# A change to a kernel

A Trainium2 kernel in raw Bass for eight cores. Each change is traced through the code before it is run; then its result is given, and at the end why.

## The inputs

From the reference program:

~~~python
kernel_name = 'mk_macaron_d2_jaxref_r4_1ac6cd'
~~~

The reference program's inputs, by name, type and shape, before any split over the cores:

~~~text
L0_attn_x: float32 [2, 2048, 256]
L0_attn_norm1_w: float32 [256]
L0_attn_norm2_w: float32 [256]
L0_attn_in_proj_w: float32 [1280, 256]
L0_attn_out_proj_w: float32 [256, 256]
L0_attn_fc_w: float32 [1024, 256]
L0_attn_proj_w: float32 [256, 1024]
L0_ffn_gamma: float32 [256]
L0_ffn_beta: float32 [256]
L0_ffn_w_q: float32 [2048, 256]
L0_ffn_keys: float32 [8, 64, 2, 128]
L0_ffn_key_in: float32 [4096, 256]
L0_ffn_key_out: float32 [4096, 256]
L1_attn_wq: float32 [16, 256, 16]
L1_attn_bq: float32 [16, 1, 16]
L1_attn_wk: float32 [16, 256, 16]
L1_attn_bk: float32 [16, 1, 16]
L1_attn_wv: float32 [16, 256, 16]
L1_attn_bv: float32 [16, 1, 16]
L1_attn_wo: float32 [256, 256]
L1_attn_bo: float32 [256]
L1_ffn_gate_W: float32 [256, 8]
L1_ffn_gate_b: float32 [8]
L1_ffn_expert_W: float32 [8, 256, 256]
L1_ffn_expert_b: float32 [8, 256]
~~~

## The kernel

This version passes the check below. Parts that the changes do not touch are left out, as marked.

~~~python
from contextlib import ExitStack
import numpy as np
import concourse.bass as bass
from concourse import mybir
F32 = mybir.dt.float32
F16 = mybir.dt.float16
BF16 = mybir.dt.bfloat16
U32 = mybir.dt.uint32
U16 = mybir.dt.uint16
ALU = mybir.AluOpType
ACT = mybir.ActivationFunctionType
AX_X = mybir.AxisListType.X
P = 128
D = 256
DH = D // P
LN_EPS = 1e-5
def wait_count(eng, sem, count):
    if count > 0:
        eng.wait_ge(sem, count)
# ... lines 20 to 38 left out
    def sem(self, name):
        self.sems.append(self.nc.alloc_semaphore(name=f"{self.name}_{name}"))
        return self.sems[-1]
# ... lines 42 to 53 left out
def row_statistics(c, st, NT, mean, rstd, var_eps=None, x=None, x_in=None):
# ... lines 55 to 84 left out
    def root(act):
        act.wait_ge(var_ready, 1)
        act.activation(w[0][:], w[1][:], ACT.Sqrt).then_inc(root_ready, 1)
# ... lines 88 to 97 left out
def peer_ffn(nc, name, x, st, ident, ident16, NALL, NT, w, yT_dram, keys_dram, x_in=None):
    gamma, beta, w_q, keysT, key_inT, key_out = w
    H, K, NK, KD = 8, 8, 64, 128
    NE = NK * NK
    NJ = NE // P
    JG = 4
# ... lines 104 to 107 left out
    NB = 4
    MQ = P // 2 // NB
    WS = 4096.0
    KS = 64.0
# ... lines 112 to 115 left out
    with Chip(nc, name) as c:
# ... lines 117 to 134 left out
        with Chip(nc, name + "a") as a:
# ... lines 136 to 155 left out
            w_in, gb_in = a.sem("w_in"), a.sem("gb_in")
# ... lines 157 to 176 left out
            def loads(sp):
# ... lines 178 to 180 left out
                sp.dma_start(wq[:], w_q.rearrange("(r k) d -> k r d", k=KD)).then_inc(w_in, 16)
                sp.dma_start(kT[:], keysT).then_inc(w_in, 16)
# ... lines 183 to 185 left out
            with nc.Block() as block:
# ... lines 187 to 274 left out
                def _(pe):
# ... lines 276 to 283 left out
                    def fold(n):
                        hd, half = n // 2, n % 2
                        if n == 0:
                            pe.wait_ge(w_in, 32)
# ... lines 288 to 307 left out
                def _(act):
# ... lines 309 to 324 left out
                    for n, pairs in enumerate(FOLDS):
                        pairs_of(act, FOLDS[n - 1] if n else 2, pairs, yT_pair)
                        act.wait_ge(folded, n + 1)
                        act.activation(wc[:, n // 2, (n % 2) * 512:(n % 2 + 1) * 512], psW[:, n % 2, :],
                                       ACT.Copy).then_inc(fold_copied, 1)
                    pairs_of(act, FOLDS[-1], PAIRS, yT_pair)
                    act.wait_ge(var_ready, 1)
                    act.activation(rt[:], rv[:], ACT.Sqrt).then_inc(root_ready, 1)
# ... lines 333 to 341 left out
        with Chip(nc, name + "b") as b:
# ... lines 343 to 387 left out
            consts = b.sem("consts")
# ... lines 389 to 403 left out
            def before(t, g, back):
                return divmod(NG * t + g - back, NG)
            with nc.Block() as block:
                @block.gpsimd
                def _(pool):
                    pool.iota(iota8[:], [[1, K], [0, 2 * HK]], base=0, channel_multiplier=0)
                    pool.iota(iota128[:], [[1, P]], base=0, channel_multiplier=0,
                              allow_small_or_imprecise_dtypes=True).then_inc(consts, 1)
                    def step(t, i, k=None):
                        for g in range(NG):
                            for i in splits(t, g):
                                pool.wait_ge(out_high, i + 1)
                                pool.tensor_tensor(piece_of(keyout, 1, i), G[:, i % RING, :], piece_of(keyout, 0, i),
                                                   ALU.subtract).then_inc(out_low, 1)
# ... lines 418 to 442 left out
                def _(pe):
                    PASSES = ((0, 0), (0, 1), (1, 0))
                    def experts(t, g, k, i):
# ... lines 446 to 450 left out
                        for j in range(JG):
                            for h in range(DH):
                                at = h * NE + (g * JG + j) * P
# ... lines 454 to 458 left out
                    def subtract(t, g):
# ... lines 460 to 529 left out
                def _(act):
                    def split_high(t, g):
                        for i in splits(t, g):
                            act.wait_ge(out_in[i % RING], 16 * (i // RING + 1))
                            act.activation(piece_of(keyout, 0, i), G[:, i % RING, :], ACT.Copy, scale=KS)
                            act.activation(G[:, i % RING, :], G[:, i % RING, :], ACT.Copy, scale=KS).then_inc(out_high, 1)
                    def high(t, g):
                        act.wait_ge(prod_ready, NG * t + g + 1)
                        wait_count(act, prod_used, NG * t + g - RING + 1)
                        act.activation(GP[:, g % RING, 0, :], bank(t, g), ACT.Copy).then_inc(high_ready, 1)
                    def low(t, g):
                        act.wait_ge(rest_ready, NG * t + g + 1)
                        act.activation(GP[:, g % RING, 1, :], bank(t, g), ACT.Copy).then_inc(parts_ready, 1)
                    def step(t, i, k=None):
                        k = t % 2 if k is None else k
                        u = t + LEAD
                        for g in range(NG):
# ... lines 547 to 568 left out
                            if g == 3 and has(t + 3):
# ... lines 570 to 572 left out
                                act.activation(turned[:, H:2 * H, :], topi[:, H:2 * H, :], ACT.Copy).then_inc(topf_ready, 1)
                            if g % 2 == 1 and has(t + 1):
# ... lines 575 to 579 left out
                                act.activation(dst, src, ACT.Copy, scale=PS / WS).then_inc(A_ready, 1)
                            if g == 6 and has(t + 3):
                                act.wait_ge(expo_ready, t + 4)
                                act.activation(ex[:], expo[:], ACT.Exp, scale=1 / KS).then_inc(ex_ready, 1)
                            if g in (4, 6) and has(u):
# ... lines 585 to 587 left out
                                act.activation(sim[:, half * 512:(half + 1) * 512], psS[:], ACT.Copy).then_inc(sim_copied, 1)
# ... lines 589 to 593 left out
                def _(dve):
# ... lines 595 to 602 left out
                    def factors(u, h, stage, k):
# ... lines 604 to 606 left out
                        def count(width):
# ... lines 608 to 623 left out
                    def picks(u, g):
# ... lines 625 to 640 left out
                        elif g == 3:
                            dve.drain()
                            dve.tensor_tensor(expo[:], best[:], best[:, 0:1, :].broadcast_to([P, K, H]),
                                              ALU.subtract).then_inc(expo_ready, 1)
# ... lines 645 to 716 left out
                    dve.wait_ge(consts, 1)
# ... lines 718 to 721 left out
def moe_ffn(nc, name, x, st, ident, NT, w, tokens=None, x_stored=None):
# ... lines 723 to 725 left out
    KS = 512.0
# ... lines 727 to 730 left out
    with Chip(nc, name) as c:
# ... lines 732 to 759 left out
        w_in, consts = c.sem("w_in"), c.sem("consts")
        y_ready, turned, turn_copied = c.sem("y_ready"), c.sem("turned"), c.sem("turn_copied")
        w_high, w_split, parts_ready = c.sem("w_high"), c.sem("w_split"), c.sem("parts_ready")
# ... lines 763 to 780 left out
        def loads(sp):
            sp.dma_start(gw[:], gate_w.rearrange("(h p) e -> p h e", p=P)).then_inc(w_in, 16)
            sp.dma_start(gb[:], gate_b.rearrange("(e a) -> e a", a=1)).then_inc(w_in, 16)
            sp.dma_start(eb[:], expert_b).then_inc(w_in, 16)
            for h in range(DH):
                sp.dma_start(ew[:, h, :].rearrange("p (e f) -> p e f", e=E),
                             expert_w.rearrange("e (h p) f -> h p e f", p=P)[h]).then_inc(w_in, 16)
        _, statistics, root = row_statistics(c, st, NT, mean, rstd)
        with nc.Block() as block:
            @block.gpsimd
            def _(pool):
                pool.iota(iota[:], [[1, E]], base=0, channel_multiplier=0).then_inc(consts, 1)
                def step(n, k):
                    for half in range(2 if has(n + 1) else 0):
                        pool.wait_ge(turn_copied, turns_before(n + 1) + half + 1)
                        tiles = slice(2 * half, 2 * half + 2)
                        pool.tensor_tensor(yTp[:, 1 - k, 1, tiles, :, :], yT[:, 1 - k, tiles, :, :],
                                           yTp[:, 1 - k, 0, tiles, :, :], ALU.subtract).then_inc(parts_ready, 1)
# ... lines 799 to 811 left out
            def _(pe):
# ... lines 813 to 827 left out
                def bias(n, half):
# ... lines 829 to 834 left out
                def logits(n, k):
                    if n == 0:
                        pe.wait_ge(w_in, 16 * (3 + DH))
# ... lines 838 to 879 left out
            def _(act):
# ... lines 881 to 892 left out
                def step(n, k):
# ... lines 894 to 896 left out
                    if n == -1:
                        act.wait_ge(w_in, 16 * (3 + DH))
                        for h in range(DH):
                            act.activation(ewp[:, 0, h, :], ew[:, h, :], ACT.Copy, scale=KS).then_inc(w_high, 1)
                    if has(n):
                        copy_comb(n)
                    if has(n + 1):
                        act.wait_ge(gate_done, n + 2)
                        wait_count(act, logits_done, n + 1)
                        act.activation(lgT[:], psL[0:E, :], ACT.Identity, bias=gb[:]).then_inc(gate_copied, 1)
# ... lines 907 to 910 left out
            def _(dve):
                statistics(dve)
                def normalise(n):
                    wait_count(dve, turned, turns_before(n - 1) + 2 if n > 0 else 0)
                    for a in range(GT):
                        t = GT * n + a
                        ins = dve.tensor_scalar(y[:, a, :], tile_of(x, t), mean[:, one(t)], rstd[:, one(t)],
                                                ALU.subtract, ALU.mult)
                    ins.then_inc(y_ready, 1)
# ... lines 920 to 978 left out
                dve.wait_ge(consts, 1)
                def step(n, k):
                    if n == -1:
                        normalise(0)
                        for h in range(DH):
                            dve.wait_ge(w_high, h + 1)
                            dve.scalar_tensor_tensor(out=ewp[:, 1, h, :], in0=ew[:, h, :], scalar=KS, in1=ewp[:, 0, h, :],
                                                     op0=ALU.mult, op1=ALU.subtract).then_inc(w_split, 1)
                        dve.tensor_scalar(eb[:], eb[:], KS, None, ALU.mult).then_inc(w_split, 1)
                    for u in range(DUOS):
# ... lines 989 to 994 left out
                        if u == 3 and has(n + 2):
                            normalise(n + 2)
# ... lines 997 to 1013 left out
def recurrent_block(nc, name, x, st, ident, NT, SEQ, w):
    norm1, norm2, in_projT, out_projT, fcT, projT = w
# ... lines 1016 to 1018 left out
    SEG = GT * P
    NS = NT // GT
    PARTS = 5
    F = fcT.shape[2]
    MF = F // P
    KS = 512.0
# ... lines 1025 to 1027 left out
    with Chip(nc, name) as c:
        mean, rstd, var_eps = c.sb("mean", [P, NT]), c.sb("rstd", [P, NT]), c.sb("var_eps", [P, NT])
        hid = c.sb("hid", [P, MF, SEG])
        odd = c.sb("odd", [P, PARTS * DH * SEG])
        assert MF * D == DH * F and 2 * DH * F <= MF * SEG and D <= SEG
        flat_hid = hid[:].rearrange("p m n -> p (m n)")
        wi = odd[:, 0:DH * PARTS * D].rearrange("p (h n) -> p h n", h=DH)
        wf = flat_hid[:, 0:DH * F].rearrange("p (h n) -> p h n", h=DH)
        wp = flat_hid[:, DH * F:2 * DH * F].rearrange("p (m n) -> p m n", m=MF)
        wo = c.sb("wo", [P, DH, D])
        wip = c.sb("wip", [P, 2, DH, PARTS * D], F16)
        wfp = c.sb("wfp", [P, 2, DH, F], F16)
        wpp = c.sb("wpp", [P, 2, MF, D], F16)
        n1, n2 = c.sb("n1", [P, DH]), c.sb("n2", [P, DH])
        scale1 = c.sb("scale1", [P, NT])
        t1, t2, t3 = c.sb("t1", [P, NT]), c.sb("t2", [P, NT]), c.sb("t3", [P, NT])
        heads = c.sb("heads", [P, P])
        goes_on = c.sb("goes_on", [P, NS])
        two_bias, q_eps, r_eps = c.sb("two_bias", [P, 1]), c.sb("q_eps", [P, 1]), c.sb("r_eps", [P, 1])
# ... lines 1047 to 1052 left out
        qq, rq = seg("qq"), seg("rq")
# ... lines 1054 to 1059 left out
        h2T = c.sb("h2T", [P, DH, SEG])
        h2p = c.sb("h2p", [P, 2, DH, SEG], F16)
        hidp = c.sb("hidp", [P, 2, MF, SEG], F16)
        PR = 3
        psR = c.ps("psR", [P, PR, 512])
# ... lines 1065 to 1072 stand in the diff
            c.sem(n) for n in ("qq_ready", "mixed_ready", "attn_done", "x1_ready", "ms_ready", "root2_ready", "h2_ready"))
        mlp_done, mlp_added = c.sem("mlp_done"), c.sem("mlp_added")
        w_scaled, w_high, hid_high, h1_parts, h2_parts, hid_parts = (
            c.sem(n) for n in ("w_scaled", "w_high", "hid_high", "h1_parts", "h2_parts", "hid_parts"))
        TILES_P = PARTS * DH
        def runs(n):
            return 0 <= n < NS
        def run(eng, step):
            for n in range(-2, NS + 2):
# ... lines 1082 to 1101 stand in the diff
            sp.dma_start(wp, projT).then_inc(w_in, 16)
        _, statistics, root = row_statistics(c, st, NT, mean, rstd, var_eps)
        with nc.Block() as block:
            @block.gpsimd
            def _(pool):
                pool.memset(heads[:], 1.0 / HD).then_inc(consts, 1)
                pool.memset(goes_on[:], 1.0).then_inc(consts, 1)
# ... lines 1109 to 1111 left out
                pool.memset(q_eps[:], QEPS)
                pool.memset(r_eps[:], 1e-6)
                pool.wait_ge(consts, 2)
                hv = heads[:].rearrange("p (h d) -> p h d", d=HD)
                pool.affine_select(out=hv, in_=hv, compare_op=ALU.is_ge, fill=0.0, base=0,
                                   pattern=[[-HD, P // HD], [0, HD]], channel_multiplier=1).then_inc(consts, 1)
                pool.memset(goes_on[:].rearrange("p (b s) -> p b s", s=SEQ // SEG)[:, :, 0:1], 0.0)
                pool.wait_ge(consts, 3)
                pool.affine_select(out=hv, in_=hv, compare_op=ALU.is_ge, fill=0.0, base=HD - 1,
                                   pattern=[[HD, P // HD], [0, HD]], channel_multiplier=-1).then_inc(consts, 1)
                def low_turned(src, parts, base, done):
                    for half in range(2):
                        cols = slice(2 * half * P, 2 * (half + 1) * P)
                        pool.wait_ge(turn_copied, base + half + 1)
                        pool.tensor_tensor(parts[:, 1, :, cols], src[:, :, cols], parts[:, 0, :, cols], ALU.subtract
                                           ).then_inc(done, 1)
                def step(n, k):
                    if runs(n + 2):
                        low_turned(h1T, h1p, turns_h1(n), h1_parts)
# ... lines 1131 to 1136 stand in the diff
                run(pool, step)
            @block.sync
            def _(sp):
                loads(sp)
            @block.tensor
            def _(pe):
                pe.wait_ge(consts, 4)
                def turn(src, base, half):
                    wait_count(pe, turn_copied, base + half)
                    for hh in range(DH):
                        for b in range(2):
                            mm = pe.transpose(psT[:, (2 * hh + b) * P:(2 * hh + b + 1) * P],
                                              src[:, 2 * half + b, hh * P:(hh + 1) * P], ident[:])
                    mm.then_inc(turned, 1)
                def mlp(n, tiles):
                    if not runs(n):
                        return
                    if 0 in tiles:
                        pe.wait_ge(hid_parts, MF * (n + 1))
                        wait_count(pe, mlp_added, n)
                    for t in tiles:
                        for m in range(MF):
                            for e, (hpart, wpart) in enumerate(PASSES):
                                mm = pe.matmul(psM[:, t // 2, (t % 2) * D:(t % 2 + 1) * D],
                                               hidp[:, hpart, m, t * P:(t + 1) * P], wpp[:, wpart, m, :],
# ... lines 1162 to 1168 stand in the diff
                        for t in range(GT):
                            for hh in range(DH):
                                mm = pe.matmul(psX[:, t // 2, (t % 2) * D:(t % 2 + 1) * D],
                                               mixed[:, hh, t * P:(t + 1) * P], wo[:, hh, :],
                                               start=(hh == 0), stop=(hh == DH - 1))
# ... lines 1174 to 1180 stand in the diff
                            wait_count(pe, emptied, at - PR + 1)
                            for hh in range(DH):
                                for e, (wpart, hpart) in enumerate(PASSES):
                                    mm = pe.matmul(psR[:, at % PR, :], wip[:, wpart, hh, m * P:(m + 1) * P],
                                                   h1p[:, hpart, hh, :], start=(hh == 0 and e == 0),
                                                   stop=(hh == DH - 1 and e == 2))
                            mm.then_inc(filled, 1)
# ... lines 1188 to 1200 stand in the diff
                    if runs(n - 1):
                        pe.wait_ge(h2_ready, n)
                        turn(h2, turns_h2(n), 0)
                    mlp(n - 2, (2,))
                    if runs(n - 1):
                        turn(h2, turns_h2(n), 1)
                    mlp(n - 2, (3,))
# ... lines 1208 to 1214 stand in the diff
                            for hh in range(DH):
                                for e, (wpart, hpart) in enumerate(PASSES):
                                    mm = pe.matmul(psR[:, at % PR, :], wfp[:, wpart, hh, m * P:(m + 1) * P],
                                                   h2p[:, hpart, hh, :], start=(hh == 0 and e == 0),
                                                   stop=(hh == DH - 1 and e == 2))
                            mm.then_inc(filled, 1)
                run(pe, step)
            @block.scalar
            def _(act):
                root(act)
                act.wait_ge(sq1_ready, 1)
                act.activation(t2[:], t1[:], ACT.Sqrt).then_inc(root1_ready, 1)
                act.wait_ge(consts, 4)
                def copy_turned(dst, parts, base, half):
# ... lines 1229 to 1231 left out
                    act.activation(dst[:, :, cols], src, ACT.Copy)
                    act.activation(parts[:, 0, :, cols], src, ACT.Copy).then_inc(turn_copied, 1)
                def mean_square(n):
                    act.wait_ge(x1_ready, n + 1)
                    for t in range(GT):
                        if t:
                            act.drain()
                        act.activation(sq[:], x1[:, t, :], ACT.Square, accum_out=ms[:, t:t + 1])
                    act.drain()
                    act.activation(root2[:], ms[:], ACT.Sqrt, bias=r_eps[:], scale=1.0 / D).then_inc(root2_ready, 1)
# ... lines 1242 to 1248 stand in the diff
                            act.wait_ge(filled, proj_base(n) + m + 1)
                            dst = FIVE[1 - k][:, m // DH, m % DH, :]
                            src = psR[:, (proj_base(n) + m) % PR, :]
                            part = "qkvag"[m // DH]
                            if part in "qv":
                                ins = act.activation(dst, src, ACT.Copy, scale=1 / KS)
                            elif part == "k":
                                ins = act.activation(dst, src, ACT.Tanh, scale=1 / KS)
                            elif part == "a":
                                ins = act.activation(dst, src, ACT.Sigmoid, bias=two_bias[:], scale=1 / KS)
                            else:
                                ins = act.activation(dst, src, ACT.Sigmoid, scale=1 / KS)
                            ins.then_inc(emptied, 1)
# ... lines 1262 to 1274 stand in the diff
                        wait_count(act, h2_parts, 2 * (n - 1))
                        for half in range(2):
                            copy_turned(h2T, h2p, turns_h2(n), half)
                        wait_count(act, hid_parts, MF * (n - 1))
                        wait_count(act, mlp_done, n - 1)
                        for m in range(MF):
                            act.wait_ge(filled, fc_base(n) + m + 1)
                            act.activation(hid[:, m, :], psR[:, (fc_base(n) + m) % PR, :], ACT.Silu, scale=1 / KS).then_inc(emptied, 1)
# ... lines 1283 to 1293 stand in the diff
                statistics(dve)
                dve.tensor_scalar(t1[:], var_eps[:], -LN_EPS, None, ALU.add)
                dve.tensor_tensor(t2[:], rstd[:], rstd[:], ALU.mult)
                dve.drain()
                dve.tensor_tensor(t3[:], t1[:], t2[:], ALU.mult)
                dve.drain()
                dve.tensor_scalar(t1[:], t3[:], 1e-6, None, ALU.add).then_inc(sq1_ready, 1)
                dve.wait_ge(root1_ready, 1)
                dve.reciprocal(scale1[:], t2[:])
                dve.drain()
# ... lines 1304 to 1311 stand in the diff
                    dve.memset(t3[:, 0:1], 0.0).then_inc(w_scaled, 1)
                dve.wait_ge(consts, 4)
                starts = lambda ap: ap.rearrange("p h (n c) -> p h n c", c=CH)[:, :, :, 0]
                def normalise(n):
                    wait_count(dve, turned, turns_h1(n - 3) + 2 if n > 0 else 0)
                    for b in range(GT):
                        t = GT * n + b
                        ins = dve.tensor_scalar(y[:, b, :], tile_of(x, t), mean[:, one(t)], scale1[:, one(t)],
                                                ALU.subtract, ALU.mult)
                    ins.then_inc(y_ready, 1)
# ... lines 1322 to 1334 left out
                    if runs(n - 1):
                        second_norm(n - 1)
                def recurrence(n, parity):
                    five_of = FIVE[parity]
# ... lines 1339 to 1344 stand in the diff
                    dve.tensor_tensor(k, k, v, ALU.mult)
                    dve.tensor_scalar(a, a, 0.6, 0.9995, ALU.max, ALU.min)
                    dve.drain()
                    dve.tensor_copy(starts(first[:]), starts(a))
                    dve.drain()
                    for hh in range(DH):
                        dve.tensor_tensor_scan(prefix[:, hh, :], a[:, hh, :], first[:, hh, :], 0.0, ALU.mult, ALU.max)
                    dve.drain()
                    dve.tensor_scalar(ratio[:], prefix[:], 1e6, 1.0, ALU.mult, ALU.min)
                    (late_part if n == NS - 1 else middle_part)(n)
# ... lines 1355 to 1357 left out
                    for hh in range(DH):
                        dve.tensor_tensor_scan(acc[:, hh, :], a[:, hh, :], ratio[:, hh, :], state[:, hh:hh + 1],
                                               ALU.mult, ALU.add)
                    dve.drain()
                    if n < NS - 1:
# ... lines 1363 to 1365 left out
                    if n < NS - 1:
                        late_part(n)
                    dve.wait_ge(emptied, rms_base(n) + 2)
                    dve.reciprocal(rq[:], rq[:])
                    dve.drain()
                    dve.tensor_tensor(acc[:], acc[:], rq[:], ALU.mult)
                    dve.drain()
                    dve.tensor_tensor(acc[:], acc[:], v, ALU.subtract)
# ... lines 1374 to 1377 left out
                    dve.tensor_tensor(mixed[:], acc[:], v, ALU.add).then_inc(mixed_ready, 1)
                def finish(n):
# ... lines 1380 to 1382 left out
                    dve.scalar_tensor_tensor(out=xs, in0=psM[:].rearrange("p a n -> p (a n)"), scalar=RES / KS, in1=xs,
                                             op0=ALU.mult, op1=ALU.add).then_inc(mlp_added, 1)
                def first_residual(n):
                    for b in range(GT):
                        t = GT * n + b
                        dve.tensor_scalar(x1[:, b, :], tile_of(x, t), mean[:, one(t)], rstd[:, one(t)],
                                          ALU.subtract, ALU.mult)
# ... lines 1390 to 1392 left out
                    dve.scalar_tensor_tensor(out=x1f, in0=psX[:].rearrange("p a n -> p (a n)"), scalar=RES, in1=x1f,
                                             op0=ALU.mult, op1=ALU.add).then_inc(x1_ready, 1)
                    dve.drain()
                    t = GT * n
# ... lines 1397 to 1419 stand in the diff
                    dve.drain()
# ... lines 1421 to 1426 stand in the diff
                            dve.bn_stats(st[:, t, :], x[:, t, :])
                run(dve, step)
                dve.drain()
                row_stats(NS - 1)
def attention(nc, name, x, st, ident, identb, NB, NOWN, w, q_dram, k_dram, max_dram):
    wqk, bqk, wv, bv, woT, bo = w
    NH, HD = 16, 16
    NT = NB + NOWN
# ... lines 1435 to 1442 left out
    SCALE = float(1.0 / np.sqrt(HD))
    KB = 4
# ... lines 1445 to 1448 left out
    NGK = NB // GT
    HEADS_M = P // HD
    assert NB == KB * ST and SQ == 512 and GT * P == 512
    with Chip(nc, name) as c:
        vaug = c.sb("vaug", [P, NH, NB, HD + 1])
        att = c.sb("att", [P, NH, ST, HD])
        with Chip(nc, name + "a") as a:
# ... lines 1456 to 1464 left out
            parts = a.sb("parts", [P, 2, DH, 3, 512], BF16)
            psT, psR, psV = a.ps("psT", [P, 2, 512]), a.ps("psR", [P, 2, DH, 512]), a.ps("psV", [P, 2, 512])
            w_in, y_ready, turned, turn_copied, qk_done, qk_copied, split_ready, v_done, v_copied = (
                a.sem(n) for n in ("w_in", "y_ready", "turned", "turn_copied", "qk_done", "qk_copied",
                                   "split_ready", "v_done", "v_copied"))
            stored = [a.sem(f"stored{k}") for k in range(2)]
            def loads(sp):
                sp.dma_start(wqk_sb[:], wqk).then_inc(w_in, 16)
                sp.dma_start(bqk_sb[:], bqk).then_inc(w_in, 16)
                sp.dma_start(wv_sb[:], wv).then_inc(w_in, 16)
                sp.dma_start(bv_sb[:], bv).then_inc(w_in, 16)
# ... lines 1476 to 1478 left out
            with nc.Block() as block:
# ... lines 1480 to 1483 left out
                def _(sp):
                    loads(sp)
                    for g in range(NG):
                        sp.wait_ge(split_ready, g + 1)
                        dst, at = (k_dram, g * 512) if g < NGK else (q_dram, 0)
                        for m in range(DH):
                            heads = slice(m * HEADS_M, (m + 1) * HEADS_M)
                            for part in range(3):
                                sp.dma_start(dst[heads, part, :, at:at + 512], parts[:, g % 2, m, part, :]
# ... lines 1493 to 1496 left out
                def _(dve):
                    statistics(dve)
                    def normalise(g):
                        wait_count(dve, turned, 2 * (g - 1))
                        for q in range(GT):
                            t = g * GT + q
                            ins = dve.tensor_scalar(y[:, g % 2, q, :], x[:, t, :], mean[:, one(t)], rstd[:, one(t)],
                                                    ALU.subtract, ALU.mult)
                        ins.then_inc(y_ready, 1)
# ... lines 1506 to 1528 left out
                def _(pe):
# ... lines 1530 to 1539 left out
                    for g in range(NG):
                        if g == 0:
                            pe.wait_ge(w_in, 64)
# ... lines 1543 to 1561 left out
                def _(act):
# ... lines 1563 to 1572 left out
                    for g in range(NG):
                        if g == 0:
                            act.wait_ge(w_in, 64)
# ... lines 1576 to 1587 left out
        with Chip(nc, name + "b") as u_:
# ... lines 1589 to 1605 left out
            (consts, zeroed, ones_there, scores_done, slot_read, m_ready, m_turned, m_stored, m_in, keys_done, exp_ready, pv_done,
             vh_ready, o_copied, o_turned) = (
                u_.sem(n) for n in ("consts", "zeroed", "ones_there", "scores_done", "slot_read", "m_ready", "m_turned", "m_stored",
# ... lines 1609 to 1613 left out
            def runs(n):
                return 0 <= n < NH
# ... lines 1616 to 1622 left out
            with nc.Block() as block:
                @block.gpsimd
                def _(pool):
                    pool.memset(mcat[:], 0.0).then_inc(consts, 1)
                    pool.wait_ge(consts, 1)
# ... lines 1628 to 1655 left out
                def _(pe):
# ... lines 1657 to 1666 left out
                    def by_key(n, t, kb):
                        at = NB * n + KB * t + kb
                        if t == 0 and kb == 0:
                            pe.wait_ge(m_in, 16 * (n + 1))
                        wait_count(pe, exp_ready, at - 2)
# ... lines 1672 to 1712 left out
                def _(act):
                    for n in steps:
                        for t in range(ST):
                            if runs(n):
                                wait_count(act, pv_done, ST * n + t - RP + 1)
                                for kb in range(KB):
                                    at = NB * n + KB * t + kb
                                    act.wait_ge(keys_done, at + 1)
                                    act.activation(pt[:, (ST * n + t) % RP, kb, :], psE[:, at % 3, :], ACT.Exp,
                                                   scale=SCALE).then_inc(exp_ready, 1)
                            if t == 1 and runs(n - 1):
                                act.wait_ge(pv_done, ST * n)
                                wait_count(act, o_turned, n - 1)
                                act.activation(oS[:], psO[:], ACT.Copy).then_inc(o_copied, 1)
                @block.vector
                def _(dve):
                    dve.wait_ge(consts, 1)
                    part_of = lambda j: mcat[:, j * ST:(j + 1) * ST]
                    def maxima(v):
# ... lines 1732 to 1742 left out
                        dve.tensor_tensor(part_of(2), mr[:], part_of(1), ALU.subtract).then_inc(m_ready, 1)
# ... lines 1744 to 1769 left out
        with Chip(nc, name + "c") as o:
# ... lines 1771 to 1775 left out
            w_in, gathered, turned, turn_copied, projected, added = (
                o.sem(n) for n in ("w_in", "gathered", "turned", "turn_copied", "projected", "added"))
            with nc.Block() as block:
                @block.sync
                def _(sp):
                    sp.dma_start(wo_sb[:], woT).then_inc(w_in, 16)
                    sp.dma_start(bo_sb[:], bo).then_inc(w_in, 16)
                @block.vector
                def _(dve):
# ... lines 1785 to 1787 left out
                    dve.wait_ge(w_in, 32)
# ... lines 1789 to 1798 left out
                def _(pe):
# ... lines 1800 to 1805 left out
                    def project(t):
                        if t == 0:
                            pe.wait_ge(w_in, 32)
# ... lines 1809 to 1863 left out
def build(nc, a, out, q_dram, k_dram, max_dram, yT_dram, keys_dram):
    tokens = out.rearrange("(t p) d -> p t d", p=P)
    x_in = a["x"].rearrange("(t p) d -> p t d", p=P)
    NALL, NB, NOWN = x_in.shape[1], SEQ // P, tokens.shape[1]
# ... lines 1868 to 1884 left out
def kernel(L0_attn_x, L0_attn_norm1_w, L0_attn_norm2_w, L0_attn_in_proj_w, L0_attn_out_proj_w, L0_attn_fc_w,
# ... lines 1886 to 1917 left out
    q_dram = nc.dram_tensor("q_scratch", (16, 3, D // 16, own), BF16, kind="Internal").ap()
    k_dram = nc.dram_tensor("k_scratch", (16, 3, D // 16, S), BF16, kind="Internal").ap()
# ... lines 1920 to 1925 left out
~~~

## The check

Each version is built for the chip and then run in the instruction-level simulator with its race detector on. The run must end, and the outputs must be finite and agree with the reference within bounds. A version can fail by a data race, a semaphore race, a deadlock, NaN or inf, wrong values, a read of memory that it has not written, or a refusal by the build. The simulator fills memory that was never written with NaN and refuses most reads of bytes that still belong to an earlier tile.

## Change 1, to the kernel above

~~~diff
--- before.py
+++ after.py
@@ -1065,8 +1065,9 @@
         psT = c.ps("psT", [P, 512])
         psX = c.ps("psX", [P, 2, 512])
         psM = c.ps("psM", [P, 2, 512])
-        w_in, wi_in, consts, sq1_ready, root1_ready, weights_ready = (
-            c.sem(n) for n in ("w_in", "wi_in", "consts", "sq1_ready", "root1_ready", "weights_ready"))
+        w_in, n1_in, consts, sq1_ready, root1_ready, weights_ready = (
+            c.sem(n) for n in ("w_in", "n1_in", "consts", "sq1_ready", "root1_ready", "weights_ready"))
+        wi_in = [c.sem(f"wi_in{hh}") for hh in range(DH)]
         y_ready, turned, turn_copied, filled, emptied = (
             c.sem(n) for n in ("y_ready", "turned", "turn_copied", "filled", "emptied"))
         qq_ready, mixed_ready, attn_done, x1_ready, ms_ready, root2_ready, h2_ready = (
@@ -1082,20 +1083,25 @@
                 step(n, n % 2)
         def before(n, uses):
             return sum(uses(e) for e in range(-2, n))
+        def step_base(n):
+            return before(n, lambda e: TILES_P * runs(e + 1) + MF * runs(e - 1) + DH * runs(e))
+        def heads_first(n):
+            return n == 0
         def proj_base(n):
-            return before(n, lambda e: TILES_P * runs(e + 1) + MF * runs(e - 1) + DH * runs(e))
+            return step_base(n) + (DH * runs(n) if heads_first(n) else 0)
         def rms_base(n):
-            return proj_base(n) + TILES_P * runs(n + 1)
+            return step_base(n) + (0 if heads_first(n) else TILES_P * runs(n + 1))
         def fc_base(n):
-            return rms_base(n) + DH * runs(n)
+            return step_base(n) + TILES_P * runs(n + 1) + DH * runs(n)
         def turns_h1(n):
             return before(n, lambda e: 2 * runs(e - 1) + 2 * runs(e + 2))
         def turns_h2(n):
             return turns_h1(n) + 2 * runs(n + 2)
-        SPLIT = ((wi, wip), (wf, wfp), (wp, wpp))
+        REST = ((wf, wfp), (wp, wpp))
         def loads(sp):
-            sp.dma_start(n1[:], norm1).then_inc(wi_in, 16)
-            sp.dma_start(wi, in_projT).then_inc(wi_in, 16)
+            sp.dma_start(n1[:], norm1).then_inc(n1_in, 16)
+            for hh in range(DH):
+                sp.dma_start(wi[:, hh, :], in_projT[:, hh, :]).then_inc(wi_in[hh], 16)
             sp.dma_start(n2[:], norm2).then_inc(w_in, 16)
             sp.dma_start(wf, fcT).then_inc(w_in, 16)
             sp.dma_start(wo[:], out_projT).then_inc(w_in, 16)
@@ -1131,6 +1137,8 @@
                     if runs(n - 1):
                         low_turned(h2T, h2p, turns_h2(n), h2_parts)
                         for m in range(MF):
+                            if n == NS and m % 2:
+                                continue
                             pool.wait_ge(hid_high, MF * (n - 1) + m + 1)
                             pool.tensor_tensor(hidp[:, 1, m, :], hid[:, m, :], hidp[:, 0, m, :], ALU.subtract
                                                ).then_inc(hid_parts, 1)
@@ -1162,7 +1170,16 @@
                                                start=(m == 0 and e == 0), stop=(m == MF - 1 and e == 2))
                     if GT - 1 in tiles:
                         mm.then_inc(mlp_done, 1)
+                def head_sums(n):
+                    pe.wait_ge(qq_ready, n + 1)
+                    for hh in range(DH):
+                        at = rms_base(n) + hh
+                        wait_count(pe, emptied, at - PR + 1)
+                        pe.matmul(psR[:, at % PR, :], heads[:], qq[:, hh, :], start=True, stop=True
+                                  ).then_inc(filled, 1)
                 def step(n, k):
+                    if heads_first(n):
+                        head_sums(n)
                     if runs(n - 1):
                         pe.wait_ge(mixed_ready, n)
                         wait_count(pe, x1_ready, n - 1)
@@ -1174,7 +1191,7 @@
                         mm.then_inc(attn_done, 1)
                     if runs(n + 1):
                         if n == -1:
-                            pe.wait_ge(weights_ready, 1)
+                            pe.wait_ge(weights_ready, DH)
                         pe.wait_ge(h1_parts, 2 * (n + 2))
                         for m in range(TILES_P):
                             at = proj_base(n) + m
@@ -1188,13 +1205,8 @@
                     if runs(n + 2):
                         pe.wait_ge(y_ready, n + 3)
                         turn(y, turns_h1(n), 0)
-                    if runs(n):
-                        pe.wait_ge(qq_ready, n + 1)
-                        for hh in range(DH):
-                            at = rms_base(n) + hh
-                            wait_count(pe, emptied, at - PR + 1)
-                            pe.matmul(psR[:, at % PR, :], heads[:], qq[:, hh, :], start=True, stop=True
-                                      ).then_inc(filled, 1)
+                    if runs(n) and not heads_first(n):
+                        head_sums(n)
                     if runs(n + 2):
                         turn(y, turns_h1(n), 1)
                     mlp(n - 2, (0, 1))
@@ -1208,7 +1220,7 @@
                     if runs(n - 1):
                         pe.wait_ge(h2_parts, 2 * n)
                         if n == 1:
-                            pe.wait_ge(weights_ready, 3)
+                            pe.wait_ge(weights_ready, DH + 2)
                         for m in range(MF):
                             at = fc_base(n) + m
                             wait_count(pe, emptied, at - PR + 1)
@@ -1242,7 +1254,19 @@
                 def hid_parts_high(n, m):
                     act.wait_ge(emptied, fc_base(n) + m + 1)
                     act.activation(hidp[:, 0, m, :], hid[:, m, :], ACT.Copy).then_inc(hid_high, 1)
+                def roots(n):
+                    wait_count(act, mixed_ready, n)
+                    for hh in range(DH):
+                        act.wait_ge(filled, rms_base(n) + hh + 1)
+                        act.activation(rq[:, hh, :], psR[:, (rms_base(n) + hh) % PR, :], ACT.Sqrt, bias=q_eps[:]).then_inc(emptied, 1)
+                def in_weights_high(hh):
+                    act.wait_ge(w_scaled, hh + 1)
+                    act.activation(wip[:, 0, hh, :], wi[:, hh, :], ACT.Copy, scale=KS).then_inc(w_high, 1)
                 def step(n, k):
+                    if heads_first(n):
+                        roots(n)
+                    if n == -2:
+                        in_weights_high(0)
                     if runs(n + 1):
                         wait_count(act, mixed_ready, n)
                         for m in range(TILES_P):
@@ -1262,13 +1286,12 @@
                     if runs(n + 2):
                         wait_count(act, h1_parts, 2 * (n + 2))
                         copy_turned(h1T, h1p, turns_h1(n), 0)
+                    if n == -2:
+                        in_weights_high(1)
                     if runs(n - 1):
                         mean_square(n - 1)
-                    if runs(n):
-                        wait_count(act, mixed_ready, n)
-                        for hh in range(DH):
-                            act.wait_ge(filled, rms_base(n) + hh + 1)
-                            act.activation(rq[:, hh, :], psR[:, (rms_base(n) + hh) % PR, :], ACT.Sqrt, bias=q_eps[:]).then_inc(emptied, 1)
+                    if runs(n) and not heads_first(n):
+                        roots(n)
                     if runs(n + 2):
                         copy_turned(h1T, h1p, turns_h1(n), 1)
                     if runs(n - 1):
@@ -1283,11 +1306,10 @@
                             if m > 0:
                                 hid_parts_high(n, m - 1)
                         hid_parts_high(n, MF - 1)
-                    if n in (-2, -1):
-                        for e, (w, parts) in enumerate(SPLIT):
-                            if (e == 0) == (n == -2):
-                                act.wait_ge(w_scaled, min(e + 1, 2))
-                                act.activation(parts[:, 0, :, :], w, ACT.Copy, scale=KS).then_inc(w_high, 1)
+                    if n == -1:
+                        act.wait_ge(w_scaled, DH + 1)
+                        for w, parts in REST:
+                            act.activation(parts[:, 0, :, :], w, ACT.Copy, scale=KS).then_inc(w_high, 1)
                 run(act, step)
             @block.vector
             def _(dve):
@@ -1304,8 +1326,17 @@
                 newton(dve, scale1[:], t1[:], t3[:])
                 dve.tensor_tensor(scale1[:], scale1[:], rstd[:], ALU.mult)
                 dve.drain()
-                def scale_weights(w, n, arrived, count):
-                    dve.wait_ge(arrived, count)
+                def scale_in_weights(hh):
+                    if hh == 0:
+                        dve.wait_ge(n1_in, 16)
+                    dve.wait_ge(wi_in[hh], 16)
+                    dve.tensor_scalar(wi[:, hh, :], wi[:, hh, :], n1[:, hh:hh + 1], None, ALU.mult).then_inc(w_scaled, 1)
+                def in_weights_low(hh):
+                    dve.wait_ge(w_high, hh + 1)
+                    dve.scalar_tensor_tensor(out=wip[:, 1, hh, :], in0=wi[:, hh, :], scalar=KS, in1=wip[:, 0, hh, :],
+                                             op0=ALU.mult, op1=ALU.subtract).then_inc(weights_ready, 1)
+                def scale_rest(w, n):
+                    dve.wait_ge(w_in, 64)
                     for hh in range(DH):
                         dve.tensor_scalar(w[:, hh, :], w[:, hh, :], n[:, hh:hh + 1], None, ALU.mult)
                     dve.drain()
@@ -1339,6 +1370,8 @@
                     q, k, v, a, g = (five_of[:, part] for part in range(PARTS))
                     dve.wait_ge(emptied, proj_base(n - 1) + 2)
                     dve.tensor_tensor(qq[:], q, q, ALU.mult).then_inc(qq_ready, 1)
+                    if heads_first(n):
+                        normalise(n + 2)
                     if n == NS - 1:
                         middle_part(n)
                     dve.wait_ge(emptied, proj_base(n - 1) + 8)
@@ -1397,23 +1430,26 @@
                     xs = x[:, t:t + GT, :].rearrange("p a n -> p (a n)")
                     dve.tensor_tensor(xs, xs, x1f, ALU.add)
                 def split_rest(e):
-                    w, parts = SPLIT[e]
-                    dve.wait_ge(w_high, e + 1)
+                    w, parts = REST[e]
+                    dve.wait_ge(w_high, DH + e + 1)
                     dve.scalar_tensor_tensor(out=parts[:, 1, :, :], in0=w, scalar=KS, in1=parts[:, 0, :, :],
                                              op0=ALU.mult, op1=ALU.subtract).then_inc(weights_ready, 1)
                 def step(n, k):
-                    if runs(n + 2):
+                    if n == -2:
+                        scale_in_weights(0)
+                    if runs(n + 2) and not heads_first(n):
                         normalise(n + 2)
                     if n == -2:
-                        scale_weights(wi, n1, wi_in, 32)
-                        split_rest(0)
+                        scale_in_weights(1)
+                        in_weights_low(0)
+                        in_weights_low(1)
                     if n == -1:
-                        scale_weights(wf, n2, w_in, 64)
+                        scale_rest(wf, n2)
                     if runs(n):
                         recurrence(n, k)
                         if n == 0:
+                            split_rest(0)
                             split_rest(1)
-                            split_rest(2)
                     else:
                         middle_part(n)
                         late_part(n)
@@ -1421,6 +1457,11 @@
                     row_stats(n - 3)
                     if runs(n - 2):
                         finish(n - 2)
+                    if n == NS:
+                        for m in range(1, MF, 2):
+                            dve.wait_ge(hid_high, MF * (n - 1) + m + 1)
+                            dve.tensor_tensor(hidp[:, 1, m, :], hid[:, m, :], hidp[:, 0, m, :], ALU.subtract
+                                              ).then_inc(hid_parts, 1)
                 def row_stats(n):
                     if runs(n):
                         for t in range(GT * n, GT * (n + 1)):
~~~

### Trace

1. The hunks in order, all in `recurrent_block`.
   - Semaphores: `wi_in` becomes a list of DH=2, and `n1_in` is new.
   - Index bases: `step_base` and `heads_first` are new; `proj_base`, `rms_base` and `fc_base` are rewritten (psR ring of 3 banks, `filled`, `emptied`). `SPLIT` becomes `REST`. `loads` fetches `wi` as two DMAs.
   - Pool: at n == NS the odd m of `hidp[:, 1, m, :]` are skipped.
   - PE: `head_sums` moves to the front of step 0; `weights_ready` is awaited at DH and DH+2.
   - ACT: `roots` moves to the front of step 0; `in_weights_high(0/1)` run in step -2; the `REST` halves run in step -1.
   - DVE: `scale_in_weights`, `in_weights_low` and `scale_rest` replace `scale_weights`. `normalise(2)` moves into `recurrence(0)`. `split_rest` is renumbered. At n == NS, DVE writes the odd m of `hidp` low parts.

2. Does every psR index keep a single use? `before` sums the same uses per step.
   - Step -1 has `step_base` 0 and uses 0..9 for projections, so `step_base(0)` = 10.
   - For n=0: `rms_base(0)` = 10, giving 10 and 11. `proj_base(0)` = 12, giving 12..21. `fc_base(0)` = 22 is unused because `runs(-1)` is false.
   - For n=1: `step_base(1)` = 10+10+2 = 22, projections 22..31, heads 32 and 33, fc from 34.
   - The PE issue order matches: heads then projections at 0, projections, heads, fc at 1. The sets are contiguous and disjoint.

3. Ring reuse at step 0. Head at=10 goes to bank 1, last used by at=7, and waits `emptied` 8. Head at=11 waits 9 and goes to bank 2. Projection at=12 waits 10 and takes bank 0, last read by 9. Projection at=13 waits 11, which is the `roots` read of at=10 in bank 1. ACT performs `roots(0)` before its projection loop, in the same order as PE. Only ACT increments `emptied` and only PE increments `filled`, so no bank meets two engines.

4. Do DVE waits on `emptied` still name the right copies? `recurrence(0)` waits `proj_base(-1) + 2` = 2 for q, then 8, then `rms_base(0) + 2` = 12. The last value is reached by the second `roots` increment. `recurrence(1)` waits `proj_base(0) + 2` = 14, which is projections 12 and 13, then 20. Both match.

5. Can the new order at step 0 close a cycle?
   - PE `head_sums(0)` waits `qq_ready` 1. DVE gives it in `recurrence(0)` after `emptied` 2, from ACT step -1.
   - ACT `roots(0)` waits `filled` 11 and 12, both from `head_sums(0)`.
   - PE then projects tile group 1 after `h1_parts` 4, which rests on Pool and on ACT copies of step -1, already issued before `roots(0)`.
   - PE `turn(y, ...)` waits `y_ready` 3, from `normalise(2)`, which DVE issues right after `qq` and before its wait for `emptied` 8.
   - `normalise(2)` waits `turned` at `turns_h1(-1) + 2` = 4, supplied by PE in step -1.
   Each edge points backward.

6. `normalise(n + 2)` at n=0 carries no `runs` test. Is NS above 2? `goes_on` is split by `s=SEQ // SEG`. `attention` asserts `NB == KB * ST` with KB=4 and SQ=512. If ST is SQ/P=4, NB is 16, SEQ is 2048 and SEQ//SEG is 4, making NS a multiple of 4. The line defining ST is left out, but a pipeline of at least four segments fits all printed lines. Tile indices 8..11 then lie inside x.

7. `qq` and `rq` for n=0. DVE writes `qq`, and PE reads it after `qq_ready`. `roots(0)` keeps the same conditions (`mixed_ready` count 0, `filled`) and writes `rq`. DVE reads `rq` after `emptied` 12. The older ACT placement had no extra wait towards DVE either, and the producer of `filled` itself follows `qq_ready`. `normalise(2)` between them touches only y; the y bytes were freed by `turned` 4.

8. Weight loading. `n1_in` gets 16. Each `wi_in[hh]` has one DMA, and DVE waits the full 16, as the DMA page of the Trainium skill demands. `w_in` still gets n2, wf, wo and wp, 64 in total, and `scale_rest` waits 64. The slice `in_projT[:, hh, :]` has shape [P, 1280], as has `wi[:, hh, :]`.

9. Step -2 by hand.
   - DVE scales half 0 (`w_scaled` 1), normalises (`y_ready` 1), scales half 1 (`w_scaled` 2), waits `w_high` 1, then `w_high` 2.
   - ACT waits `w_scaled` 1 and gives `w_high` 1; it copies turned half 0 (needs `turned` 1, from `y_ready` 1), waits `w_scaled` 2, gives `w_high` 2, and then copies half 1.
   - PE turn half 1 waits `turn_copied` 1, given. Nothing circles.

10. The drain between scaling and the low part is gone. Can `in_weights_low` read stale `wi`? The Trainium skill's VectorE page warns that a same-engine read after write needs a semaphore. Here the chain is DVE `.then_inc(w_scaled, 1)`, ACT `wait_ge(w_scaled, hh + 1)`, ACT `.then_inc(w_high, 1)`, DVE `wait_ge(w_high, hh + 1)`. For hh=1 the counts are 2 and 2. The write is complete before the read.

11. Renumbered weight counts. `scale_rest` adds one `w_scaled` through the `memset` of t3, total 3 = DH+1, which ACT awaits. ACT then gives `w_high` 3 and 4, and `split_rest(0)` and `(1)` wait DH+1=3 and DH+2=4. `weights_ready` is 2 after the in-weights and 4 after the rest; PE waits 2 at n=-1 and 4 at n=1. PE sees both halves of `wip`, since each low part follows its high part.

12. Aliasing: `wi` lies in `odd`, and `wf` and `wp` in `hid`. ACT writes a FIVE buffer only after `filled` 1 or later, and that matmul followed `weights_ready` 2, hence all reads of `wi`. ACT writes `hid` first at step 1 after fc matmuls that followed `weights_ready` 4. Both overwrites are ordered.

13. `hid_parts` now has two incrementing engines. Can a wait be met by a wrong mix? The DVE increments occur only at n=NS after `hid_high` MF*(NS-1)+m+1. ACT makes those after its own wait for `hid_parts` MF*(NS-1), so every earlier Pool increment has landed. The one later wait is PE `mlp(NS-1)` for MF*NS, the full total of even and odd m. No partial count is awaited in that step.

14. Memory for the split low parts. DVE writes `hidp[:, 1, m, :]` for odd m, Pool the even ones: disjoint. The previous readers, PE `mlp(NS-2)`, are closed by `mlp_done` NS-1, which ACT awaits before the fc loop. `hid[:, m]` is complete, since `hid_parts_high` waits `emptied` before its copy. The operands are all SBUF tensors starting at partition 0, legal for DVE, and in one quadrant.

15. Deadlock at n=NS? DVE runs `finish(NS-2)` first; PE `mlp(NS-2)` needs only `hid_parts` MF*(NS-1), h2 turns and ACT copies. Then PE fc fills, ACT gives `hid_high`, DVE finishes the odd m. At step NS+1 PE takes `mlp(NS-1)` with `mlp_added` NS-1 already given, and DVE `finish(NS-1)` comes after its own increments. It closes.

16. Semaphore growth is two names in one block; the total cannot be formed from the printed lines, and the growth is small. No SBUF or PSUM is added.

17. Weighing: no fault followed from any step. The riskiest new access is the DVE write of odd `hidp` low parts with a shared `hid_parts`, closed by the full-total wait `pe.wait_ge(hid_parts, MF * (n + 1))` and the `hid_high` wait before each write. Next is the dropped drain, closed by `dve.wait_ge(w_high, hh + 1)`. The forecast is that the version passes.

Verdict before the run: it passes the check (chance of passing: 90 in 100).

### Result

The version passed the check. It also gave the right result on a Trainium2 chip.

## Why change 1 passed

A near version failed with a semaphore race:

~~~text
SemaphoreRace: DVE (I-30266) waits for semaphore $102 mix_wi_in >= 32, which can be met by SP (I-27432) (incremented it to 16), SP (I-27433) (incremented it to 32) and also by SP (I-27433) (incremented it to 32), SP (I-27434) (incremented it to 48): on hardware the wait may pass after either.
~~~

From that version to this one:

~~~diff
--- before.py
+++ after.py
@@ -1066,6 +1066,7 @@
         psX = c.ps("psX", [P, 2, 512])
         psM = c.ps("psM", [P, 2, 512])
-        w_in, wi_in, consts, sq1_ready, root1_ready, weights_ready = (
-            c.sem(n) for n in ("w_in", "wi_in", "consts", "sq1_ready", "root1_ready", "weights_ready"))
+        w_in, n1_in, consts, sq1_ready, root1_ready, weights_ready = (
+            c.sem(n) for n in ("w_in", "n1_in", "consts", "sq1_ready", "root1_ready", "weights_ready"))
+        wi_in = [c.sem(f"wi_in{hh}") for hh in range(DH)]
         y_ready, turned, turn_copied, filled, emptied = (
             c.sem(n) for n in ("y_ready", "turned", "turn_copied", "filled", "emptied"))
@@ -1099,7 +1100,7 @@
         REST = ((wf, wfp), (wp, wpp))
         def loads(sp):
-            sp.dma_start(n1[:], norm1).then_inc(wi_in, 16)
+            sp.dma_start(n1[:], norm1).then_inc(n1_in, 16)
             for hh in range(DH):
-                sp.dma_start(wi[:, hh, :], in_projT[:, hh, :]).then_inc(wi_in, 16)
+                sp.dma_start(wi[:, hh, :], in_projT[:, hh, :]).then_inc(wi_in[hh], 16)
             sp.dma_start(n2[:], norm2).then_inc(w_in, 16)
             sp.dma_start(wf, fcT).then_inc(w_in, 16)
@@ -1327,5 +1328,7 @@
                 dve.drain()
                 def scale_in_weights(hh):
-                    dve.wait_ge(wi_in, 32 + 16 * hh)
+                    if hh == 0:
+                        dve.wait_ge(n1_in, 16)
+                    dve.wait_ge(wi_in[hh], 16)
                     dve.tensor_scalar(wi[:, hh, :], wi[:, hh, :], n1[:, hh:hh + 1], None, ALU.mult).then_inc(w_scaled, 1)
                 def in_weights_low(hh):
@@ -1451,4 +1454,8 @@
                         middle_part(n)
                         late_part(n)
+                    dve.drain()
+                    row_stats(n - 3)
+                    if runs(n - 2):
+                        finish(n - 2)
                     if n == NS:
                         for m in range(1, MF, 2):
@@ -1456,8 +1463,4 @@
                             dve.tensor_tensor(hidp[:, 1, m, :], hid[:, m, :], hidp[:, 0, m, :], ALU.subtract
                                               ).then_inc(hid_parts, 1)
-                    dve.drain()
-                    row_stats(n - 3)
-                    if runs(n - 2):
-                        finish(n - 2)
                 def row_stats(n):
                     if runs(n):
~~~

The place most likely to break is the loading of `wi`. It now comes in two halves, and DVE starts on half 0 while the other DMA may be in flight. `scale_in_weights` waits `dve.wait_ge(n1_in, 16)` once and then `dve.wait_ge(wi_in[hh], 16)`. Each semaphore has one DMA, so 16 can mean only that one.

The near version put `n1` and both halves on one `wi_in` and waited `32 + 16 * hh`. The message names that wait at 32: it can be met by I-27432 with I-27433, or by I-27433 with I-27434. By the order of `loads` and the counts 16, 32 and 48 these are `n1`, half 0 and half 1. The diff also moves the odd `hidp` low parts behind `finish(n - 2)`; the message reports nothing there. The second pair leaves `n1` unproven. The wait for 48 needed the full total and was sound.

The ground is in the message and in the DMA page of the Trainium skill: DMAs of one queue are not ordered in completion. So DMAs in flight need separate semaphores unless each increment that a wait does not count is ordered after the wait or after the increments that it counts. A stale read on a chip from the near version was not run. The old kernel also shared `wi_in`, between `n1` and all of `wi`, but awaited the full 32.

The dropped drain is covered by the trip through ACT: `w_scaled`, then `w_high`. The shared `hid_parts` is covered because ACT waits `MF * (n - 1)` before any last-step `hid_high`, and PE then awaits all `MF * NS`.

The trace in hindsight. The forecast was right. Step 8 decided the point that the near version got wrong: one DMA for each `wi_in[hh]`, the full 16 awaited, and 4 × 16 = 64 on `w_in`. Steps 10 and 13 closed the drain and the second incrementing engine. Step 15 is incomplete where it says that PE `mlp(NS-2)` needs only `hid_parts`, h2 turns and ACT copies: it also waits for `mlp_added` NS-2, which `finish(NS-3)` gives in DVE step NS-1, so its conclusion holds. The recount agrees: `step_base` 0, 10 and 22 for n = -1, 0 and 1, heads at 10 and 11, and `w_high` 2 then 4. Step 6 inferred ST from a left-out line, and step 12 relied on the left-out definition of `FIVE`; the pass settles both for this simulator run, and the chip run gave the right result. Step 17 ranked `hidp` as riskiest and left the `wi_in` split unnamed, though step 8 had closed it.

To carry over. When one load is split into several DMAs, check for every wait on their semaphore that each increment it does not count is ordered after the wait or after the increments it counts, or that each DMA has its own semaphore.
